# A change to a kernel

A Trainium2 kernel in raw Bass. Each change is traced through the code before it is run; then its result is given, and at the end why.

## The inputs

From the reference program:

~~~python
kernel_name = 'mk_lm_tower_d4_tok_ids512_r4_7ccc0a'
~~~

The reference program's inputs, by name, type and shape:

~~~text
x: int32 [8, 512]
L0_tok_conv_w: float32 [128, 8000, 3]
L0_attn_W_q: float32 [128, 128]
L0_attn_W_k: float32 [128, 128]
L0_attn_W_v: float32 [512, 128]
L0_attn_W_out: float32 [128, 512]
L0_ffn_gfc1_w: float32 [128, 128]
L0_ffn_gfc1_b: float32 [128]
L0_ffn_gfc2_w: float32 [8, 128]
L0_ffn_gfc2_b: float32 [8]
L0_ffn_W1: float32 [512, 128]
L0_ffn_b1: float32 [512]
L0_ffn_W2: float32 [128, 512]
L0_ffn_b2: float32 [128]
L0_ffn_ln_g: float32 [128]
L0_ffn_ln_b: float32 [128]
L0_ffn_tv_W1: float32 [8, 512, 128]
L0_ffn_tv_b1: float32 [8, 512]
L0_ffn_tv_W2: float32 [8, 128, 512]
L0_ffn_tv_b2: float32 [8, 128]
L0_ffn_tv_ln_g: float32 [8, 128]
L0_ffn_tv_ln_b: float32 [8, 128]
L1_attn_W_Q: float32 [128, 128]
L1_attn_W_K: float32 [128, 128]
L1_attn_W_V: float32 [128, 128]
L1_attn_W_G: float32 [128, 128]
L1_attn_W_O: float32 [128, 128]
L1_attn_gn_weight: float32 [128]
L1_attn_gn_bias: float32 [128]
L1_ffn_gate_weight: float32 [1, 128, 8]
L1_ffn_experts: float32 [8, 128, 128]
L2_attn_Wx: float32 [128, 64]
L2_attn_Wt: float32 [128, 64]
L2_attn_bt: float32 [64]
L2_attn_Wa: float32 [64, 1]
L2_attn_ba: float32 [1]
L2_ffn_router_w: float32 [8, 128]
L2_ffn_w_gate: float32 [8, 128, 256]
L2_ffn_w_up: float32 [8, 128, 256]
L2_ffn_w_down: float32 [8, 256, 128]
L3_attn_W: float32 [384, 128]
L3_attn_b: float32 [384]
L3_ffn_gate_w: float32 [64, 128]
L3_ffn_w1: float32 [64, 128, 64]
L3_ffn_w3: float32 [64, 128, 64]
L3_ffn_w2: float32 [64, 64, 128]
L3_ffn_sw1: float32 [128, 128]
L3_ffn_sw3: float32 [128, 128]
L3_ffn_sw2: float32 [128, 128]
~~~

## The kernel

This version passes the check below. Parts that the changes do not touch are left out, as marked.

~~~python
import numpy as np
import concourse.bass as bass
from concourse import mybir
from contextlib import ExitStack
F32 = mybir.dt.float32
I32 = mybir.dt.int32
U32 = mybir.dt.uint32
ALU = mybir.AluOpType
ACT = mybir.ActivationFunctionType
AX = mybir.AxisListType
P = 128
B, T, D = 8, 512, 128
NC_ = T // P
NT = B * NC_
# ... lines 15 to 18 left out
PAIRS = B // 2
LN_EPS = 1e-5
CE, CH, CAP = 64, 64, 256
ROUTE_SCALE = 2.5
class Layer(ExitStack):
# ... lines 24 to 26 left out
    def semaphore(self, name):
        self.sems.append(self.nc.alloc_semaphore(name))
        return self.sems[-1]
    def sb(self, name, shape, dtype=F32):
        return self.enter_context(self.nc.sbuf_tensor(name, shape, dtype))
# ... lines 32 to 35 left out
class Signal:
    def __init__(self, ctx, nc, name, per=0):
        self.sem = ctx.semaphore(name)
        self.per = per
    def at(self, i, k):
        return i * self.per + k
# ... lines 42 to 61 left out
class Memory:
    def __init__(self, ctx, nc, dram):
        self.ctx, self.nc, self.dram = ctx, nc, dram
# ... lines 65 to 69 left out
    def sb(self, name, shape, dtype=F32):
        return self.ctx.enter_context(self.nc.sbuf_tensor(name, shape, dtype))
    def load(self, layer, name):
# ... lines 73 to 75 left out
        s = layer.semaphore(f"loaded_{name}_{len(self.load_log)}")
# ... lines 77 to 79 left out
def token_conv(ctx, nc, m):
    gathered = [Signal(ctx, nc, f"tok_gathered{b}") for b in range(B)]
    ids_in = Signal(ctx, nc, "tok_ids_in")
    summed = Signal(ctx, nc, "tok_summed")
    copied = Signal(ctx, nc, "tok_copied")
    loads = [(n, *m.load(m.ctx, n)) for n in ("ident", "prev", "prev_edge", "next", "next_edge")]
    rest = [(n, *m.load(m.ctx, n)) for n in m.early]
    ids = m.sb("ids", [P, NT], I32)
    rows = m.big[:, 0:NT * TAPS * D].rearrange("p (n k) -> p n k", n=NT)
    with nc.Block() as block:
        @block.sync
        def _(sp):
            for _, t, s, src in loads + rest:
                sp.dma_start(t[:, :], src).then_inc(s, 16)
            sp.wait_ge(gathered[B - 1].sem, 16 * NC_)
            sp.dma_start(m.queues.rearrange("(n p r) d -> p n (r d)", p=P, r=4),
                         m.zeros[:, :].rearrange("p (o x) -> p o x", o=1).broadcast_to([P, CE * CAP // T + 4, T])).then_inc(m.queues_zero, 16)
        @block.gpsimd
        def _(pool):
            pool.dma_start(ids[:, :], m.dram["ids"]).then_inc(ids_in.sem, 16)
            pool.wait_ge(ids_in.sem, 16)
            for n in range(NT):
                pool.indirect_dma_start(
                    out=rows[:, n, :], out_offset=None, in_=m.dram["table"],
                    in_offset=bass.IndirectOffsetOnAxis(ap=ids[:, n:n + 1].bitcast(U32), axis=0),
                ).then_inc(gathered[n // NC_].sem, 16)
        @block.tensor
        def _(pe):
            for name, _, s, _ in loads:
                pe.wait_ge(s, 16)
            for b in range(B):
# ... lines 111 to 122 left out
                last.then_inc(summed.sem, 1)
        @block.vector
        def _(dve):
            for b in range(B):
                dve.wait_ge(summed.sem, b + 1)
                nc.vector.tensor_copy(m.h[:, b * NC_:(b + 1) * NC_, :],
                                      m.bank[b % 4][:, :].rearrange("p (c d) -> p c d", c=NC_)).then_inc(copied.sem, 1)
class Norm:
    def __init__(self, ctx, nc, m, tag, slots=(0, 1)):
# ... lines 132 to 137 left out
        self.ready = Signal(ctx, nc, tag + "_norm_ready", n)
# ... lines 139 to 155 left out
    def vector_scale(self, dve, i, src, out):
        nc, m = self.nc, self.m
        for k, s in enumerate(self.slots):
# ... lines 159 to 162 left out
            last.then_inc(self.ready.sem, 1)
# ... lines 164 to 167 left out
    def gpsimd(self, pool, i):
        for k, s in enumerate(self.slots):
            pool.wait_ge(self.var.sem, self.var.at(i, k + 1))
            self.nc.gpsimd.tensor_tensor(self.m.nrstd[s][:, :], self.m.nrstd[s][:, :], self.m.minus_half[:, 0:NC_],
                                         ALU.pow).then_inc(self.root.sem, 1)
def linear_attention(ctx, nc, m):
    S = range(2)
    sig = lambda name, per: Signal(ctx, nc, "la_" + name, per)
    norm = Norm(ctx, nc, m, "la")
# ... lines 177 to 187 left out
    XN, XT = m.XN, m.XT
    QT, KT, EX = m.t512a, m.t512b, m.t512c
    KM, A, V, KTOK, ST, OT = m.KM, m.A, m.V, m.KTOK, m.ST, m.OT
    w = m.w
    with nc.Block() as block:
# ... lines 193 to 275 left out
        def _(pe):
            for n in ("wq", "wk", "wv", "wout", "same_head"):
                pe.wait_ge(m.loaded[n], 16)
            with pe.Fori(0, PAIRS) as i:
                for s in S:
                    pe.wait_ge(norm.ready.sem, norm.ready.at(i, s + 1))
# ... lines 282 to 357 left out
def modulated_ffn(ctx, nc, m):
    S = range(2)
    sig = lambda name, per: Signal(ctx, nc, "mf_" + name, per)
# ... lines 361 to 366 left out
    tv1_in, tv2_in, w1_in, w2_in = (ctx.semaphore("loaded_" + n) for n in ("tv1", "tv2", "W1", "W2"))
# ... lines 368 to 379 left out
    norm, norm2 = Norm(ctx, nc, m, "mf"), Norm(ctx, nc, m, "mf2")
    xt_ps, xt_sb, gh_ps, gh_sb = sig("xt_ps", 2), sig("xt_sb", 2), sig("gh_ps", 2), sig("gh_sb", 2)
    gate_ps, gate_sb, small_ps, small_sb = sig("gate_ps", 0), sig("gate_sb", 0), sig("small_ps", 0), sig("small_sb", 0)
    gs_sb, xn_kept = sig("gs_sb", 2), sig("xn_kept", 32)
    XN = m.XN
# ... lines 385 to 387 left out
    over = lambda v, n=NC_: v.rearrange("p (o t) -> p o t", o=1).broadcast_to([P, n, v.shape[-1]])
    with nc.Block() as block:
        @block.sync
        def _(sp):
            for _, t, sem, src in late:
                sp.dma_start(t[:, :], src).then_inc(sem, 16)
            sp.dma_start(tv1[:, :, :].rearrange("p a t -> p (a t)"), m.dram["task_W1"]).then_inc(tv1_in, 16)
            sp.dma_start(tv2[:, :, :].rearrange("p a t -> p (a t)"), m.dram["task_W2"]).then_inc(tv2_in, 16)
            sp.dma_start(W1, m.dram["W1"]).then_inc(w1_in, 16)
            sp.dma_start(W2, m.dram["W2"]).then_inc(w2_in, 16)
            with sp.Fori(0, PAIRS) as i:
                for s in S:
                    sp.wait_ge(norm.ready.sem, norm.ready.at(i, s + 1))
                    sp.dma_start(m.XNA[:, bass.ds((2 * i + s) * NC_, NC_), :], XN[s][:, :, :]).then_inc(xn_kept.sem, 16)
        @block.vector
        def _(dve):
            with dve.Fori(0, PAIRS) as i:
# ... lines 405 to 407 left out
                dve.wait_ge(xn_kept.sem, xn_kept.at(i, 32))
# ... lines 409 to 411 left out
            nc.vector.tensor_scalar(gcol[:, :], m.bank[0][:, 0:B], 1.0 / T, w["gfc2_b"][:, 0:1], ALU.mult, ALU.add).then_inc(gate_sb.sem, 1)
# ... lines 413 to 417 left out
            nc.vector.tensor_tensor(b1m[:, :, :], m.bank[1][:, 0:G4 * B].rearrange("p (g b) -> p g b", g=G4),
                                    w["b1"][:, :].rearrange("p (g o) -> p g o", o=1).broadcast_to([P, G4, B]), ALU.add).then_inc(small_sb.sem, 1)
# ... lines 420 to 422 left out
            for sem in (m.loaded["gate_pad"], w1_in, w2_in):
                dve.wait_ge(sem, 16)
            with dve.Fori(0, PAIRS) as i:
# ... lines 426 to 442 left out
                for s in S:
                    dve.wait_ge(norm2.ready.sem, norm2.ready.at(i, s + 1))
# ... lines 445 to 479 left out
        def _(pe):
            pe.wait_ge(m.loaded["gfc1"], 16)
            with pe.Fori(0, PAIRS) as i:
                for s in S:
                    pe.wait_ge(norm.ready.sem, norm.ready.at(i, s + 1))
# ... lines 485 to 492 left out
            pe.wait_ge(gh_sb.sem, B)
            nc.tensor.matmul(m.bank[0][:, 0:B], w["gfc2_rep"][:, :], GH[:, :], start=True, stop=True).then_inc(gate_ps.sem, 1)
# ... lines 495 to 531 left out
def retention(ctx, nc, m):
    S = range(2)
    sig = lambda name, per: Signal(ctx, nc, "re_" + name, per)
    w = m.w
    late = [(n, *m.load(ctx, n)) for n in ("r_wq", "r_wk", "r_wv", "r_wg", "r_wo", "gn", "decay_q", "decay_k")]
    XN, XT, QT, KT, KM, KTOK, ST = m.XN, m.XT, m.t512a, m.t512b, m.KM, m.KTOK, m.ST
    G = [m.t512c[s][:, 0, :] for s in S]
    TH = [m.t512c[s][:, 1, :] for s in S]
    A = [m.big[:, s * 8 * T:(s + 1) * 8 * T].rearrange("p (a c t) -> p a c t", a=NH, c=NC_) for s in S]
    VP = [[m.big[:, (16 + 2 * s + par) * T:(17 + 2 * s + par) * T].rearrange("p (c n) -> p c n", c=NC_) for par in range(2)] for s in S]
    V = [m.big[:, (20 + s) * T:(21 + s) * T].rearrange("p (c n) -> p c n", c=NC_) for s in S]
    Y = [m.big[:, (22 + s) * T:(23 + s) * T] for s in S]
# ... lines 544 to 548 left out
    norm = Norm(ctx, nc, m, "re")
# ... lines 550 to 560 left out
    with nc.Block() as block:
# ... lines 562 to 566 left out
        def _(dve):
            for n in ("decay_q", "decay_k"):
                dve.wait_ge(m.loaded[n], 16)
            with dve.Fori(0, PAIRS) as i:
# ... lines 571 to 593 left out
                for s in S:
                    dve.wait_ge(y_sb.sem, y_sb.at(i, s + 1))
                    nc.vector.tensor_reduce(gsum[s][:, :], group(Y[s]), AX.X, ALU.add).then_inc(gstep.sem, 1)
# ... lines 597 to 599 left out
                for s in S:
                    dve.wait_ge(gstep.sem, gstep.at(i, 2 + s + 1))
                    nc.vector.tensor_tensor(group(Y[s]), group(Y[s]), wide(gsum[s][:, :]), ALU.subtract).then_inc(gstep.sem, 1)
                for s in S:
                    dve.wait_ge(sq_sb.sem, sq_sb.at(i, s + 1))
                    nc.vector.tensor_reduce(gvar[s][:, :], group(SQ[s]), AX.X, ALU.add).then_inc(gstep.sem, 1)
# ... lines 606 to 608 left out
                for s in S:
                    dve.wait_ge(root.sem, root.at(i, s + 1))
                    nc.vector.tensor_tensor(group(Y[s]), group(Y[s]), wide(gvar[s][:, :]), ALU.mult).then_inc(gn_sb.sem, 1)
# ... lines 612 to 623 left out
        def _(pool):
# ... lines 625 to 628 left out
            with pool.Fori(0, PAIRS) as i:
                norm.gpsimd(pool, i)
                for s in S:
                    pool.wait_ge(root_in.sem, root_in.at(i, s + 1))
                    nc.gpsimd.tensor_tensor(gvar[s][:, :], gvar[s][:, :], m.minus_half[:, 0:NC_ * NH], ALU.pow).then_inc(root.sem, 1)
        @block.scalar
        def _(act):
# ... lines 636 to 638 left out
            with act.Fori(0, PAIRS) as i:
# ... lines 640 to 662 left out
                for s in S:
                    act.wait_ge(tok_ps.sem, tok_ps.at(i, s + 1))
                    nc.scalar.copy(Y[s], m.bank[4 * s + 3][:, :]).then_inc(y_sb.sem, 1)
                for s in S:
                    act.wait_ge(gstep.sem, gstep.at(i, 4 + s + 1))
                    nc.scalar.activation(SQ[s], Y[s], ACT.Square).then_inc(sq_sb.sem, 1)
# ... lines 669 to 675 left out
        def _(pe):
            for n in ("r_wq", "r_wk", "r_wv", "r_wg", "r_wo"):
                pe.wait_ge(m.loaded[n], 16)
            with pe.Fori(0, PAIRS) as i:
                for s in S:
                    pe.wait_ge(norm.ready.sem, norm.ready.at(i, s + 1))
# ... lines 682 to 750 left out
def balanced_experts(ctx, nc, m):
    S = range(2)
    E, M, ITERS = 8, T // 8, 8
    BE = B * E
    sig = lambda name, per: Signal(ctx, nc, "be_" + name, per)
    w = m.w
    late = [(n, *m.load(ctx, n)) for n in ("gate_w", "experts", "later_expert")]
    XN, XT, XTA = m.XN, m.XT, m.XTA
# ... lines 759 to 771 left out
    norm = Norm(ctx, nc, m, "be")
# ... lines 773 to 779 left out
    with nc.Block() as block:
        @block.sync
        def _(sp):
# ... lines 783 to 788 left out
            sp.wait_ge(xt_kept.sem, 16 * B)
            sp.wait_ge(lg_sb.sem, B)
# ... lines 791 to 798 left out
        def _(dve):
# ... lines 800 to 810 left out
            dve.wait_ge(lg_sb.sem, B + 1)
            with dve.Fori(0, ITERS) as k:
                dve.wait_ge(col_ps.sem, col_ps.at(k, 1))
                nc.vector.tensor_reduce(colsum[:, :], m.bank[0][:, 0:NC_ * BE].rearrange("p (c n) -> p n c", c=NC_), AX.X, ALU.add).then_inc(step.sem, 1)
# ... lines 815 to 817 left out
                nc.vector.tensor_tensor(G.rearrange("p (c n) -> p c n", c=NC_), G.rearrange("p (c n) -> p c n", c=NC_),
                                        colsum[:, :].rearrange("p (o n) -> p o n", o=1).broadcast_to([P, NC_, BE]), ALU.mult).then_inc(step.sem, 1)
                dve.wait_ge(step.sem, step.at(k, 3))
                nc.vector.tensor_reduce(rowsum[:, :], GR, AX.X, ALU.add).then_inc(step.sem, 1)
# ... lines 822 to 824 left out
                nc.vector.tensor_tensor(GR, GR, rowsum[:, :].rearrange("p (n o) -> p n o", o=1).broadcast_to([P, NC_ * B, E]), ALU.mult).then_inc(col_in.sem, 1)
            chain = [0]
            def link(ins):
                chain[0] += 1
                ins.then_inc(pick.sem, 1)
                dve.wait_ge(pick.sem, chain[0])
# ... lines 831 to 854 left out
            with dve.Fori(0, PAIRS) as i:
                hs = [m.h[:, bass.ds((2 * i + s) * NC_, NC_), :] for s in S]
                for c in range(NC_):
# ... lines 858 to 866 left out
                    for s in S:
                        dve.wait_ge(yw_sb.sem, yw_sb.at(i, 2 * c + s + 1))
                        nc.vector.tensor_reduce(YR[s][:, c * D:(c + 1) * D], YW[s][:, 8 * (c % 2):8 * (c % 2) + 8, :].rearrange("p e d -> p d e"),
                                                AX.X, ALU.add).then_inc(yr_sb.sem, 1)
# ... lines 871 to 885 left out
        def _(pe):
            for n in ("gate_w", "experts", "later_expert"):
                pe.wait_ge(m.loaded[n], 16)
            with pe.Fori(0, PAIRS) as i:
                for s in S:
                    pe.wait_ge(norm.ready.sem, norm.ready.at(i, s + 1))
# ... lines 892 to 899 left out
            pe.wait_ge(lg_sb.sem, B + 1)
# ... lines 901 to 926 left out
class Top2:
    STEPS = 11
    def __init__(self, ctx, nc, m, tag, rows, E, per=1):
# ... lines 930 to 937 left out
    def vector(self, dve, i, values):
        nc, E, rows = self.nc, self.E, self.rows
        over = lambda v: v.rearrange("p (n o) -> p n o", o=1).broadcast_to([P, rows, E])
        n = [0]
        def link(ins):
            n[0] += 1
            ins.then_inc(self.step.sem, 1)
            dve.wait_ge(self.step.sem, self.step.at(i, n[0]))
# ... lines 946 to 955 left out
def attention_and_experts(ctx, nc, m):
    S = range(2)
# ... lines 958 to 965 left out
    XN, XT = m.XN, m.XT
    sig = lambda name, per: Signal(ctx, nc, "aa_" + name, per)
# ... lines 968 to 975 left out
    norm = Norm(ctx, nc, m, "aa")
# ... lines 977 to 980 left out
    E, H = 8, 256
# ... lines 982 to 986 left out
    sig = lambda name, per: Signal(ctx, nc, "rf_" + name, per)
    wgu = ctx.sb("rf_wgu", [P, E, 2 * H])
    wd = ctx.sb("rf_wd", [P, E, HB, D])
    wgu_in, wd_in = ctx.semaphore("loaded_wgu"), ctx.semaphore("loaded_wd")
# ... lines 991 to 1014 left out
    def summed(t):
# ... lines 1016 to 1018 left out
    with nc.Block() as block:
        @block.sync
        def _(sp):
            for _, t, sem, src in late:
                sp.dma_start(t[:, :], src).then_inc(sem, 16)
            sp.dma_start(wgu[:, :, :].rearrange("p e n -> p (e n)"), m.dram["wgu"]).then_inc(wgu_in, 16)
            sp.dma_start(wd[:, :, :, :].rearrange("p e a d -> p (e a d)"), m.dram["wdown"]).then_inc(wd_in, 16)
            sp.wait_ge(ones_in.sem, 1)
            with sp.Fori(0, PAIRS) as i:
                for s in S:
                    sp.wait_ge(norm.ready.sem, norm.ready.at(i, s + 1))
                    sp.dma_start(XA[:, bass.ds((2 * i + s) * NC_, NC_), 0:D], XN[s][:, :, :]).then_inc(xa_kept.sem, 16)
# ... lines 1031 to 1040 left out
        def _(dve):
# ... lines 1042 to 1064 left out
            def mixture(j, t):
# ... lines 1066 to 1076 left out
                if t == 26:
                    dve.wait_ge(lg_sb.sem, lg_sb.at(j, 1))
                    top.vector(dve, j, lg[:, :, :])
                    nc.vector.tensor_tensor(e2[:, :], top.v[:, 1, :], top.v[:, 0, :], ALU.subtract).then_inc(e2_in.sem, 1)
# ... lines 1081 to 1195 left out
        def _(pe):
# ... lines 1197 to 1211 left out
            def mixture(j, t):
                for s in S:
                    if t == 15 + 4 * s:
                        pe.wait_ge(norms[s].ready.sem, norms[s].ready.at(j, 1))
# ... lines 1216 to 1273 left out
            with pe.Fori(0, PAIRS) as i:
                for s in S:
                    pe.wait_ge(norm.ready.sem, norm.ready.at(i, s + 1))
# ... lines 1277 to 1300 left out
def batch_attention(ctx, nc, m):
    S = range(2)
    sig = lambda name, per: Signal(ctx, nc, "ba_" + name, per)
# ... lines 1304 to 1317 left out
    XN, XT = m.XN, m.XT
    norm = Norm(ctx, nc, m, "ba")
# ... lines 1320 to 1325 left out
    with nc.Block() as block:
# ... lines 1327 to 1335 left out
        def _(dve):
            dve.wait_ge(m.loaded["b_b"], 16)
            with dve.Fori(0, NC_) as c:
# ... lines 1339 to 1344 left out
                for l in range(L + 1):
                    if l < L:
                        if l >= 4:
                            dve.wait_ge(sc.sem, sc.at(c, l - 3))
                        nc.vector.tensor_tensor(PR[l % 4], K3, q_of(l).rearrange("p (o x) -> p o x", o=1).broadcast_to([P, L, D]), ALU.mult).then_inc(pr.sem, 1)
                    if l:
                        dve.wait_ge(pr.sem, pr.at(c, l))
                        nc.vector.tensor_reduce(SC[:, (l - 1) * L * NH:l * L * NH], PR[(l - 1) % 4].rearrange("p m (h x) -> p (m h) x", x=DH),
                                                AX.X, ALU.add).then_inc(sc.sem, 1)
                n = [0]
                def link(ins):
                    n[0] += 1
                    ins.then_inc(st.sem, 1)
                    dve.wait_ge(st.sem, st.at(c, n[0]))
# ... lines 1359 to 1363 left out
                nc.vector.tensor_tensor(lmh(SC), lmh(SC), wide_m(mx[:, :]), ALU.subtract).then_inc(ex_in.sem, 1)
# ... lines 1365 to 1372 left out
                for l in range(L + 1):
# ... lines 1374 to 1379 left out
                    if l:
                        dve.wait_ge(pv.sem, pv.at(c, l))
                        nc.vector.tensor_reduce(O[:, l - 1, :], PR[(l - 1) % 4].rearrange("p m x -> p x m"), AX.X, ALU.add).then_inc(ov.sem, 1)
# ... lines 1383 to 1395 left out
        def _(pe):
            pe.wait_ge(m.loaded["b_w"], 16)
            with pe.Fori(0, NC_) as c:
                for s in S:
                    pe.wait_ge(norm.ready.sem, norm.ready.at(c, s + 1))
                    for k in range(NC_):
                        last = nc.tensor.transpose(m.bank[4 * s][:, k * P:(k + 1) * P], XN[s][:, k, :], w["ident"][:, :])
                    last.then_inc(xt_ps.sem, 1)
# ... lines 1404 to 1409 stand in the diff
    w = m.w
    late = [(n, *m.load(ctx, n)) for n in ("c_gate", "ramp", "earlier", "spare", "sw1", "sw3", "sw2")]
    R8 = 2 * NC_
    XN, XT = m.XN, m.XT
    sc = ctx.sb("cr_sc", [P, R8, CE])
    M = ctx.sb("cr_m", [P, R8, CE])
# ... lines 1416 to 1430 stand in the diff
    with nc.Block() as block:
        @block.sync
# ... lines 1433 to 1452 stand in the diff
            dve.wait_ge(based.sem, 1)
            for n in ("ramp", "spare"):
                dve.wait_ge(m.loaded[n], 16)
            with dve.Fori(0, PAIRS) as i:
                hs = [m.h[:, bass.ds((2 * i + s) * NC_, NC_), :] for s in S]
                norm.vector(dve, i, hs, [XN[s] for s in S])
# ... lines 1459 to 1465 left out
                nc.vector.tensor_copy(CU[:, 0, :], base[:, :]).then_inc(cu.sem, 1)
                nc.vector.tensor_tensor(M[:, :, :], top.oh[0][:, :, :], top.oh[1][:, :, :], ALU.add).then_inc(cu.sem, 1)
                for n in range(R8):
                    dve.wait_ge(cu.sem, cu.at(i, n + 2))
                    last = nc.vector.tensor_tensor(CU[:, n + 1, :] if n + 1 < R8 else base[:, :], CU[:, n, :], M[:, n, :], ALU.add)
                    last.then_inc(cu.sem, 1)
                dve.wait_ge(cu.sem, cu.at(i, R8 + 2))
                nc.vector.tensor_tensor(vsum[:, :], top.v[:, 0, :], top.v[:, 1, :], ALU.add).then_inc(cu_sb.sem, 1)
# ... lines 1474 to 1481 left out
                def link(ins):
                    n[0] += 1
                    ins.then_inc(pst.sem, 1)
                    dve.wait_ge(pst.sem, pst.at(i, n[0]))
                dve.wait_ge(pos_ps.sem, pos_ps.at(i, 1))
                count = m.bank[5][:, :].rearrange("p (n e) -> p n e", e=CE)
                for k in range(2):
                    link(nc.vector.tensor_tensor(top.oh[k][:, :, :], top.oh[k][:, :, :], count, ALU.mult))
                    link(nc.vector.tensor_reduce(pos[:, k, :], top.oh[k][:, :, :], AX.X, ALU.add))
                link(nc.vector.tensor_scalar(val[:, :, :], pos[:, :, :], float(CAP), None, ALU.is_lt))
                link(nc.vector.tensor_scalar(slot[:, :, :], top.r[:, :, :], -float(CAP), float(CE * CAP), ALU.mult, ALU.add))
                link(nc.vector.tensor_tensor(slot[:, :, :], slot[:, :, :], pos[:, :, :], ALU.add))
# ... lines 1494 to 1500 stand in the diff
                nc.vector.tensor_tensor(m.place[:, bass.ds(i, 1), :].rearrange("p o (k n) -> p (o k) n", k=2), slot[:, :, :], val[:, :, :], ALU.mult).then_inc(kept.sem, 1)
                nc.vector.tensor_tensor(m.share[:, bass.ds(i, 1), :].rearrange("p o (k n) -> p (o k) n", k=2), top.v[:, :, :],
                                        vsum[:, :].rearrange("p (o n) -> p o n", o=1).broadcast_to([P, 2, R8]), ALU.mult).then_inc(kept.sem, 1)
                for s in S:
                    dve.wait_ge(y_ps.sem, y_ps.at(i, s + 1))
                    nc.vector.scalar_tensor_tensor(hs[s], OUT(s)[:, :].rearrange("p (c d) -> p c d", c=NC_), 0.5, hs[s], ALU.mult, ALU.add).then_inc(h_sb.sem, 1)
# ... lines 1507 to 1513 stand in the diff
                for s in S:
                    act.wait_ge(xt_ps.sem, xt_ps.at(i, s + 1))
                    nc.scalar.copy(XT[s][:, :], m.bank[4 * s][:, :]).then_inc(xt_sb.sem, 1)
                act.wait_ge(lg_ps.sem, lg_ps.at(i, 1))
# ... lines 1518 to 1522 left out
        def _(pe):
            for name in ("c_gate", "earlier", "sw1", "sw3", "sw2"):
                pe.wait_ge(m.loaded[name], 16)
            with pe.Fori(0, PAIRS) as i:
                for s in S:
                    pe.wait_ge(norm.ready.sem, norm.ready.at(i, s + 1))
# ... lines 1529 to 1531 left out
                for s in S:
                    pe.wait_ge(xt_sb.sem, xt_sb.at(i, s + 1))
                    for c in range(NC_):
                        n = s * NC_ + c
                        last = nc.tensor.matmul(m.bank[1][:, n * CE:(n + 1) * CE], XT[s][:, c * P:(c + 1) * P], w["c_gate"][:, :], start=True, stop=True)
# ... lines 1537 to 1540 left out
                pe.wait_ge(cu_sb.sem, cu_sb.at(i, 1))
                flat = lambda v: v.rearrange("p n e -> p (n e)")
                nc.tensor.matmul(m.bank[5][:, :], w["earlier"][:, :], flat(M[:, :, :]), start=True, stop=False)
                nc.tensor.matmul(m.bank[5][:, :], w["ones"][:, 0:P], flat(CU[:, 0:R8, :]), start=False, stop=True).then_inc(pos_ps.sem, 1)
                for s in S:
                    pe.wait_ge(a_sb.sem, a_sb.at(i, s + 3))
                    for c in range(NC_):
# ... lines 1548 to 1564 stand in the diff
    AT = [m.t512c[s][:, 0, 0:2 * P] for s in S]
    x_in = [sig(f"x_in{u}", 16) for u in range(UN)]
    y_out = [sig(f"y_out{u}", 16) for u in range(UN)]
    x_free, xt_ps, xt_sb, gu_ps, th_sb, a_sb = (sig(n, UN) for n in ("x_free", "xt_ps", "xt_sb", "gu_ps", "th_sb", "a_sb"))
    aa_sb, at_ps, at_sb, y_ps, y_sb = (sig(n, UN) for n in ("aa_sb", "at_ps", "at_sb", "y_ps", "y_sb"))
# ... lines 1570 to 1574 left out
    rows = lambda t, k: t[bass.ds(k * (2 * CAP), 2 * CAP), :].rearrange("(n p) d -> p n d", p=P)
    nd = lambda v: v.rearrange("p (n d) -> p n d", d=D)
    mark = ctx.sb("ce_mark", [P, UN])
    y_free = sig("y_free", UN)
    ROOM = 2
# ... lines 1580 to 1587 stand in the diff
                    sp.dma_start(nd(X[u]), rows(m.queues, i * UN + u)).then_inc(x_in[u].sem, 16)
        @block.gpsimd
        def _(pool):
            nc.gpsimd.memset(m.pool_fence[:, 0:1], 0.0).then_inc(x_free.sem, UN)
            nc.gpsimd.memset(m.pool_fence[:, 1:2], 0.0).then_inc(y_free.sem, UN)
            with pool.Fori(0, NI) as i:
                for u in range(UN + 2):
                    if u < UN:
                        pool.wait_ge(y_sb.sem, y_sb.at(i, u + 1))
                        pool.dma_start(rows(m.results, i * UN + u), nd(Y[u])).then_inc(y_out[u].sem, 16)
                    if u >= 2:
                        v = u - 2
                        pool.wait_ge(y_out[v].sem, y_out[v].at(i, 16))
                        nc.gpsimd.tensor_tensor(mark[:, v:v + 1], m.minus_half[:, 0:1], m.minus_half[:, 0:1], ALU.mult).then_inc(y_free.sem, 1)
# ... lines 1602 to 1604 left out
        def _(dve):
            with dve.Fori(0, NI) as i:
                def last_part(u):
                    dve.wait_ge(y_ps.sem, y_ps.at(i, u + 1))
                    dve.wait_ge(y_free.sem, y_free.at(i, u + 1))
                    nc.vector.tensor_scalar(acf(Y[u]), YP(u)[:, :].rearrange("p (c a f) -> p a c f", a=2, c=QC), 0.5, None, ALU.mult).then_inc(y_sb.sem, 1)
                for u in range(UN):
# ... lines 1612 to 1614 left out
                    nc.vector.scalar_tensor_tensor(th, th, 1.0, gu[:, :, :, 0:CH], ALU.add, ALU.mult).then_inc(a_sb.sem, 1)
# ... lines 1616 to 1624 left out
                dve.wait_ge(at_ps.sem, at_ps.at(i, UN))
        @block.scalar
        def _(act):
            with act.Fori(0, NI) as i:
                for u in range(UN + 2):
# ... lines 1630 to 1634 left out
                    if 1 <= u <= UN:
# ... lines 1636 to 1639 left out
                        nc.scalar.activation(TH[v % 2][:, 0:2 * QC * CH].rearrange("p (a f) -> p a f", f=CH),
                                             GU(v)[:, :].rearrange("p (a f) -> p a f", f=2 * CH)[:, :, 0:CH], ACT.Tanh, scale=0.5).then_inc(th_sb.sem, 1)
                    if 2 <= u:
                        v = u - 2
                        act.wait_ge(at_ps.sem, at_ps.at(i, v + 1))
                        if v >= ROOM:
                            act.wait_ge(y_ps.sem, y_ps.at(i, v - ROOM + 1))
                        nc.scalar.copy(AT[v % 2], AP_(v)[:, 0:QC * P]).then_inc(at_sb.sem, 1)
# ... lines 1648 to 1655 stand in the diff
                        pe.wait_ge(x_in[u].sem, x_in[u].at(i, 16))
                        if u >= ROOM:
                            pe.wait_ge(xt_sb.sem, xt_sb.at(i, u - ROOM + 1))
                        for n in range(2 * QC):
                            last = nc.tensor.transpose(XP(u)[:, n * P:(n + 1) * P], X[u][:, n * P:(n + 1) * P], w["ident"][:, :])
                        last.then_inc(xt_ps.sem, 1)
                    if 1 <= u <= UN:
# ... lines 1663 to 1682 left out
                    if 3 <= u:
                        v = u - 3
                        pe.wait_ge(at_sb.sem, at_sb.at(i, v + 1))
                        if v >= ROOM:
                            pe.wait_ge(y_sb.sem, y_sb.at(i, v - ROOM + 1))
                        wp = w2[:, bass.ds(i * UN + v, 1), :].rearrange("p o n -> p (o n)")
                        for c in range(QC):
                            last = nc.tensor.matmul(YP(v)[:, c * 2 * D:(c + 1) * 2 * D], AT[v % 2][:, c * P:(c + 1) * P], wp, start=True, stop=True)
# ... lines 1691 to 1744 stand in the diff
    m.nmv = [m.sb(f"nmv{s}", [P, NC_, 2]) for s in range(2)]
    m.nrstd = [m.sb(f"nrstd{s}", [P, NC_]) for s in range(2)]
    m.fence = m.sb("fence", [P, 2])
    m.pool_fence = m.sb("pool_fence", [P, 2])
    m.minus_half = m.sb("minus_half", [P, 64])
    m.XN = [m.sb(f"XN{s}", [P, NC_, D]) for s in range(2)]
# ... lines 1751 to 1754 left out
    m.KM = [m.sb(f"KM{s}", [P, NH, T]) for s in range(2)]
    m.A = [m.big[:, s * 4 * T:(s + 1) * 4 * T].rearrange("p (a c t) -> p a c t", a=4, c=NC_) for s in range(2)]
    o = 8 * T
    m.V = [m.big[:, o + s * 4 * T:o + (s + 1) * 4 * T].rearrange("p (c n) -> p c n", c=NC_) for s in range(2)]
    o = 16 * T
    m.OT = [m.big[:, o + s * 4 * T:o + (s + 1) * 4 * T].rearrange("p (g n) -> p g n", g=NC_) for s in range(2)]
    m.XNA = m.big[:, 0:8 * T].rearrange("p (n d) -> p n d", d=D)
    m.XTA = m.big[:, 8 * T:16 * T]
    m.KTOK = [m.sb(f"KTOK{s}", [P, 3, D]) for s in range(2)]
    m.ST = [m.sb(f"ST{s}", [P, 3, T]) for s in range(2)]
def build(nc, dram, out, upto=None):
    whole = Layer(nc)
    with whole:
        m = Memory(whole, nc, dram)
        workspace(m)
# ... lines 1770 to 1777 stand in the diff
        with nc.Block() as block:
            @block.gpsimd
            def _(pool):
                nc.gpsimd.memset(m.minus_half[:, :], -0.5)
                nc.gpsimd.memset(m.zeros[:, :], 0.0)
# ... lines 1783 to 1786 left out
        if upto is not None:
            stored = whole.semaphore("stored")
            with nc.Block() as block:
                @block.sync
                def _(sp):
# ... lines 1792 to 1798 stand in the diff
    out = dict(shape_constants())
    out["ids"] = row(a["x"].reshape(NT, P).T)
    out["table"] = row(a["L0_tok_conv_w"].transpose(1, 2, 0).reshape(VOCAB, TAPS * D))
    out["wq"] = row(a["L0_attn_W_q"].T)
    out["wk"] = row(a["L0_attn_W_k"].T)
    out["wv"] = row(a["L0_attn_W_v"].T)
    out["wout"] = row(a["L0_attn_W_out"].T.reshape(NC_, P, D).transpose(1, 0, 2).reshape(P, NC_ * D))
    E, R = 8, 16
    rep = lambda x: row(np.repeat(x, R, axis=-1))
    spread = lambda x: row(np.concatenate([x[:, None, :], np.zeros((E, R - 1, x.shape[1]), x.dtype)], axis=1).reshape(P, -1))
    out["gfc1"] = row(a["L0_ffn_gfc1_w"].T)
# ... lines 1810 to 1817 left out
    zeros = np.zeros((P - 1 - E, 2 * D), np.float32)
# ... lines 1819 to 1837 left out
    later = (p[:, None] // 8 == q[None] // 8) & (p[:, None] > q[None])
# ... lines 1839 to 1841 left out
    out["a_bt"] = row(np.tile(a["L2_attn_bt"], 2).reshape(P, 1))
    wa = np.zeros((P, 62), np.float32)
    wa[0:64, 30], wa[64:128, 31] = a["L2_attn_Wa"][:, 0], a["L2_attn_Wa"][:, 0]
    out["a_wa"] = wa
    out["a_ba"] = row(np.tile(a["L2_attn_ba"], P).reshape(P, 1))
    out["router"] = row(a["L2_ffn_router_w"].T)
    out["ramp"] = row(np.tile(np.arange(64, 0, -1, dtype=np.float32), (P, 1)))
    out["wgu"] = row(np.concatenate([a["L2_ffn_w_gate"], a["L2_ffn_w_up"]], axis=2).transpose(1, 0, 2).reshape(P, -1))
    out["wdown"] = row(a["L2_ffn_w_down"].reshape(8, 2, P, D).transpose(2, 0, 1, 3).reshape(P, -1))
    qkv = lambda x: x.reshape((NH, 3, DH) + x.shape[1:]).swapaxes(0, 1).reshape(x.shape)
    out["b_w"] = row(qkv(a["L3_attn_W"]).T)
    out["b_b"] = row(np.tile(qkv(a["L3_attn_b"]), (P, 1)))
    out["c_gate"] = row(a["L3_ffn_gate_w"].T)
    out["earlier"] = row((p[:, None] < p[None, :]).astype(np.float32))
    out["spare"] = row((CE * CAP + np.arange(16)[None, :] * P + p[:, None]).astype(np.float32))
    for n in ("sw1", "sw3", "sw2"):
        out[n] = row(a["L3_ffn_" + n])
    out["w13"] = row(np.concatenate([a["L3_ffn_w1"], a["L3_ffn_w3"]], axis=2).transpose(1, 0, 2).reshape(P, -1))
    w2 = a["L3_ffn_w2"].reshape(CE // 2, 2, CH, D)
    pairs = np.zeros((2, CH, CE // 2, 2, D), w2.dtype)
    for e in range(2):
        pairs[e, :, :, e] = w2[:, e].transpose(1, 0, 2)
    out["w2_pairs"] = pairs.reshape(P, -1)
    return out
def kernel(**inputs):
# ... lines 1867 to 1869 left out
    arrays, dram = {}, {}
    for name, a in laid_out(inputs).items():
        arrays["in_" + name] = a
        dram[name] = nc.dram_tensor("in_" + name, a.shape, mybir.dt.from_np(a.dtype), kind="ExternalInput").ap()
# ... lines 1874 to 1877 left out
~~~

## The check

Each version is built for the chip and then run in the instruction-level simulator with its race detector on. The run must end, and the outputs must be finite and agree with the reference within bounds. A version can fail by a data race, a semaphore race, a deadlock, NaN or inf, wrong values, a read of memory that it has not written, or a refusal by the build. The simulator fills memory that was never written with NaN and refuses most reads of bytes that still belong to an earlier tile. The race detector takes semaphore waits and drains, with what follows from them, as order. Queue order serves between TensorE's matmuls and transposes, except in the row-tile case below; on another engine it does not order a compute instruction's write after an earlier compute instruction's read, whatever the distance. It also counts as data races, when nothing orders them, two engines on one PSUM bank and 32-partition quadrant, reads included; two matmuls from different row tiles of one tiling mode into one bank and quadrant; and two Pool instructions in which different Q7 cores both read or both write the same 16 partitions, the cores being counted from each operand's start partition. A wait on an engine's compute instruction covers its earlier compute instructions. Most reads of SBUF or PSUM bytes last written under another tensor's name are refused, padding included.

## Change 1, to the kernel above

~~~diff
--- before.py
+++ after.py
@@ -1404,6 +1404,15 @@
                 pe.wait_ge(xt_sb.sem, xt_sb.at(c, 2))
                 for l in range(L):
                     nc.tensor.matmul(m.bank[l][:, 0:3 * D], XT[l // 4][:, (l % 4) * P:(l % 4 + 1) * P], w["b_w"][:, :], start=True, stop=True).then_inc(ft_ps.sem, 1)
+def capacity_mixture(ctx, nc, m):
+    m.w13 = ctx.sb("w13", [P, CE, 2 * CH])
+    m.w13_in, m.w2_in = ctx.semaphore("loaded_w13"), ctx.semaphore("loaded_w2")
+    m.w2 = m.big[:, NT * D:NT * D + CE // 2 * 2 * D].rearrange("p (q n) -> p q n", n=2 * D)
+    m.place = ctx.sb("place", [P, PAIRS, 4 * NC_])
+    m.share = ctx.sb("share", [P, PAIRS, 4 * NC_])
+    capacity_routing(ctx, nc, m)
+    capacity_experts(ctx, nc, m)
+    capacity_combine(ctx, nc, m)
 def capacity_routing(ctx, nc, m):
     S = range(2)
     sig = lambda name, per: Signal(ctx, nc, "cr_" + name, per)
@@ -1416,15 +1425,16 @@
     CU = ctx.sb("cr_cu", [P, R8 + 1, CE])
     base = ctx.sb("cr_base", [P, CE])
     pos, val, slot, alt = (ctx.sb("cr_" + n, [P, 2, R8]) for n in ("pos", "val", "slot", "alt"))
-    sidx = ctx.sb("cr_sidx", [P, 2, R8], I32)
+    sidx = ctx.sb("cr_sidx", [P, PAIRS, 2 * R8], I32)
+    XNA = m.big[:, 0:NT * D].rearrange("p (n d) -> p n d", d=D)
     vsum = ctx.sb("cr_vsum", [P, R8])
     SG = [m.t512a[s] for s in S]
     norm = Norm(ctx, nc, m, "cr")
     top = Top2(ctx, nc, m, "cr", R8, CE)
     xt_ps, xt_sb, lg_ps, ex_sb, one = sig("xt_ps", 2), sig("xt_sb", 2), sig("lg_ps", 1), sig("ex_sb", 1), sig("one", 2)
     g_ps, u_ps, th_sb, a_sb, y_ps, h_sb = sig("g_ps", 2), sig("u_ps", 2), sig("th_sb", 2), sig("a_sb", 4), sig("y_ps", 2), sig("h_sb", 2)
-    cu, cu_sb, pos_ps, pst, idx_sb, kept, scattered = sig("cu", R8 + 2), sig("cu_sb", 1), sig("pos_ps", 1), sig("pst", 13), sig("idx_sb", 1), sig("kept", 2), sig("scattered", 16 * 2 * R8)
-    based = sig("based", 0)
+    cu, cu_sb, pos_ps, pst, idx_sb, kept, scattered = sig("cu", R8 + 2), sig("cu_sb", 1), sig("pos_ps", 1), sig("pst", 13), sig("idx_sb", 1), sig("kept", 2), sig("scattered", 0)
+    based, xn_kept = sig("based", 0), sig("xn_kept", 32)
     G = lambda s: m.bank[2 + 4 * s]
     U = lambda s: m.bank[3 + 4 * s]
     OUT = lambda s: m.bank[4 * s]
@@ -1433,20 +1443,29 @@
         def _(sp):
             for _, t, sem, src in late:
                 sp.dma_start(t[:, :], src).then_inc(sem, 16)
+            sp.dma_start(m.w13[:, :, :].rearrange("p e n -> p (e n)"), m.dram["w13"]).then_inc(m.w13_in, 16)
+            sp.dma_start(m.w2.rearrange("p q n -> p (q n)"), m.dram["w2_pairs"]).then_inc(m.w2_in, 16)
+            with sp.Fori(0, PAIRS) as i:
+                for s in S:
+                    sp.wait_ge(norm.ready.sem, norm.ready.at(i, s + 1))
+                    sp.dma_start(XNA[:, bass.ds((2 * i + s) * NC_, NC_), :], XN[s][:, :, :]).then_inc(xn_kept.sem, 16)
         @block.gpsimd
         def _(pool):
             nc.gpsimd.memset(base[:, :], 0.0).then_inc(based.sem, 1)
             pool.wait_ge(m.queues_zero, 16)
-            with pool.Fori(0, PAIRS) as i:
-                norm.gpsimd(pool, i)
-                pool.wait_ge(idx_sb.sem, idx_sb.at(i, 1))
-                nc.gpsimd.tensor_tensor(m.pool_fence[:, 0:1], m.minus_half[:, 0:1], m.minus_half[:, 0:1], ALU.mult)
+            norm.gpsimd(pool, 0)
+            for i in range(PAIRS):
+                pool.wait_ge(xn_kept.sem, 32 * (i + 1))
+                pool.wait_ge(idx_sb.sem, i + 1)
                 for s in S:
                     for c in range(NC_):
                         for k in range(2):
+                            q = k * R8 + s * NC_ + c
                             pool.indirect_dma_start(
-                                out=m.queues, out_offset=bass.IndirectOffsetOnAxis(ap=sidx[:, k, s * NC_ + c:s * NC_ + c + 1].bitcast(U32), axis=0),
-                                in_=XN[s][:, c, :], in_offset=None).then_inc(scattered.sem, 16)
+                                out=m.queues, out_offset=bass.IndirectOffsetOnAxis(ap=sidx[:, i, q:q + 1].bitcast(U32), axis=0),
+                                in_=XNA[:, (2 * i + s) * NC_ + c, :], in_offset=None).then_inc(scattered.sem, 16)
+                    if s == 0 and i < PAIRS - 1:
+                        norm.gpsimd(pool, i + 1)
             pool.wait_ge(scattered.sem, 16 * 2 * NT)
         @block.vector
         def _(dve):
@@ -1494,7 +1513,7 @@
                 link(nc.vector.tensor_tensor(alt[:, :, :], slot[:, :, :], w["spare"][:, :].rearrange("p (k n) -> p k n", k=2), ALU.subtract))
                 link(nc.vector.tensor_tensor(alt[:, :, :], alt[:, :, :], val[:, :, :], ALU.mult))
                 link(nc.vector.tensor_tensor(alt[:, :, :], alt[:, :, :], w["spare"][:, :].rearrange("p (k n) -> p k n", k=2), ALU.add))
-                nc.vector.tensor_copy(sidx[:, :, :], alt[:, :, :]).then_inc(idx_sb.sem, 1)
+                nc.vector.tensor_copy(sidx[:, bass.ds(i, 1), :].rearrange("p o (k n) -> p (o k) n", k=2), alt[:, :, :]).then_inc(idx_sb.sem, 1)
                 link(nc.vector.tensor_scalar(vsum[:, :], vsum[:, :], 1e-20, None, ALU.add))
                 link(nc.vector.reciprocal(vsum[:, :], vsum[:, :]))
                 link(nc.vector.scalar_tensor_tensor(top.v[:, :, :], top.v[:, :, :], ROUTE_SCALE, val[:, :, :], ALU.mult, ALU.mult))
@@ -1507,7 +1526,7 @@
                 dve.wait_ge(h_sb.sem, h_sb.at(i, 2))
                 dve.wait_ge(kept.sem, kept.at(i, 2))
                 dve.wait_ge(idx_sb.sem, idx_sb.at(i, 1))
-                dve.wait_ge(scattered.sem, scattered.at(i, 16 * 2 * R8))
+                dve.wait_ge(xn_kept.sem, xn_kept.at(i, 32))
         @block.scalar
         def _(act):
             with act.Fori(0, PAIRS) as i:
@@ -1548,17 +1567,15 @@
                         last = nc.tensor.matmul(OUT(s)[:, c * P:(c + 1) * P], SG[s][:, c * P:(c + 1) * P], w["sw2"][:, :], start=True, stop=True)
                     last.then_inc(y_ps.sem, 1)
 def capacity_experts(ctx, nc, m):
-    UN = 4
+    UN = 8
     NI = CE // 2 // UN
     S = range(2)
     sig = lambda name, per: Signal(ctx, nc, "ce_" + name, per)
     w = m.w
-    w13_in, w2_in = ctx.semaphore("loaded_w13"), ctx.semaphore("loaded_w2")
-    w13 = ctx.sb("ce_w13", [P, CE, 2 * CH])
-    w2 = m.big[:, 0:CE // 2 * 2 * D].rearrange("p (q n) -> p q n", n=2 * D)
+    w13, w2 = m.w13, m.w2
     QC = CAP // P
-    X = [m.KM[0][:, 2 * u:2 * u + 1, :].rearrange("p o t -> p (o t)") for u in range(UN)]
-    Y = [m.KM[1][:, 2 * u:2 * u + 1, :].rearrange("p o t -> p (o t)") for u in range(UN)]
+    X = [m.KM[0][:, u, :] for u in range(UN)]
+    Y = [m.KM[1][:, u, :] for u in range(UN)]
     XT = [m.XT[s] for s in S]
     TH = [m.t512a[s] for s in S]
     AA = [m.t512b[s] for s in S]
@@ -1580,8 +1597,6 @@
     with nc.Block() as block:
         @block.sync
         def _(sp):
-            sp.dma_start(w13[:, :, :].rearrange("p e n -> p (e n)"), m.dram["w13"]).then_inc(w13_in, 16)
-            sp.dma_start(w2.rearrange("p q n -> p (q n)"), m.dram["w2_pairs"]).then_inc(w2_in, 16)
             with sp.Fori(0, NI) as i:
                 for u in range(UN):
                     sp.wait_ge(x_free.sem, x_free.at(i, u + 1))
@@ -1648,8 +1663,8 @@
                 act.wait_ge(y_ps.sem, y_ps.at(i, UN))
         @block.tensor
         def _(pe):
-            pe.wait_ge(w13_in, 16)
-            pe.wait_ge(w2_in, 16)
+            pe.wait_ge(m.w13_in, 16)
+            pe.wait_ge(m.w2_in, 16)
             with pe.Fori(0, NI) as i:
                 for u in range(UN + 3):
                     if u < UN:
@@ -1691,54 +1706,45 @@
                         last.then_inc(y_ps.sem, 1)
                 pe.wait_ge(y_sb.sem, y_sb.at(i, UN))
 def capacity_combine(ctx, nc, m):
-    U2 = range(2)
-    sig = lambda name, per: Signal(ctx, nc, "cc_" + name, per)
-    idx = [ctx.sb(f"cc_idx{u}", [P, 2, NC_], I32) for u in U2]
-    share = [ctx.sb(f"cc_share{u}", [P, 2, NC_]) for u in U2]
-    Y = [m.KM[u][:, 0:2, :].rearrange("p k (c d) -> p k c d", c=NC_) for u in U2]
-    idx_sb, summed, first, fenced = sig("idx_sb", 4), sig("summed", 2), sig("first", 2), sig("fenced", 2)
-    got = [sig(f"got{u}", 16 * 2 * NC_) for u in U2]
-    stored = [sig(f"stored{u}", 16) for u in U2]
+    R8 = 2 * NC_
+    sig = lambda name: Signal(ctx, nc, "cc_" + name)
+    idx = ctx.sb("cc_idx", [P, PAIRS, 2 * R8], I32)
+    Y = [m.KM[b // 2 % 2][:, 4 * (b % 2):4 * (b % 2) + 2, :].rearrange("p k (c d) -> p k c d", c=NC_) for b in range(4)]
+    idx_sb, summed, first = sig("idx_sb"), sig("summed"), sig("first")
+    got = [sig(f"got{b}") for b in range(B)]
+    stored = sig("stored")
     with nc.Block() as block:
         @block.sync
         def _(sp):
-            with sp.Fori(0, PAIRS) as i:
-                for u in U2:
-                    sp.wait_ge(summed.sem, summed.at(i, u + 1))
-                    sp.dma_start(m.out[bass.ds(2 * i + u, 1), :, :].rearrange("o (c p) d -> p (o c) d", p=P),
-                                 m.h[:, bass.ds((2 * i + u) * NC_, NC_), :]).then_inc(stored[u].sem, 16)
-            for u in U2:
-                sp.wait_ge(stored[u].sem, 16 * PAIRS)
+            for b in range(B):
+                sp.wait_ge(summed.sem, b + 1)
+                sp.dma_start(m.out[b, :, :].rearrange("(c p) d -> p c d", p=P), m.h[:, b * NC_:(b + 1) * NC_, :]).then_inc(stored.sem, 16)
+            sp.wait_ge(stored.sem, 16 * B)
         @block.gpsimd
         def _(pool):
-            with pool.Fori(0, PAIRS) as i:
-                for u in U2:
-                    pool.wait_ge(idx_sb.sem, idx_sb.at(i, 2 * u + 2))
-                    nc.gpsimd.tensor_tensor(m.pool_fence[:, u:u + 1], m.minus_half[:, 0:1], m.minus_half[:, 0:1], ALU.mult).then_inc(fenced.sem, 1)
-                    for c in range(NC_):
-                        for k in range(2):
-                            pool.indirect_dma_start(
-                                out=Y[u][:, k, c, :], out_offset=None, in_=m.results,
-                                in_offset=bass.IndirectOffsetOnAxis(ap=idx[u][:, k, c:c + 1].bitcast(U32), axis=0)).then_inc(got[u].sem, 16)
+            pool.wait_ge(idx_sb.sem, 1)
+            for b in range(B):
+                if b >= 4:
+                    pool.wait_ge(summed.sem, b - 3)
+                for c in range(NC_):
+                    for k in range(2):
+                        q = k * R8 + b % 2 * NC_ + c
+                        pool.indirect_dma_start(
+                            out=Y[b % 4][:, k, c, :], out_offset=None, in_=m.results,
+                            in_offset=bass.IndirectOffsetOnAxis(ap=idx[:, b // 2, q:q + 1].bitcast(U32), axis=0)).then_inc(got[b].sem, 16)
         @block.vector
         def _(dve):
-            with dve.Fori(0, PAIRS) as i:
-                for u in U2:
-                    kc = lambda t: t[:, bass.ds(i, 1), :].rearrange("p o (k n) -> p (o k) n", k=2)[:, :, u * NC_:(u + 1) * NC_]
-                    nc.vector.tensor_copy(idx[u][:, :, :], kc(m.place)).then_inc(idx_sb.sem, 1)
-                    nc.vector.tensor_copy(share[u][:, :, :], kc(m.share)).then_inc(idx_sb.sem, 1)
-                for u in U2:
-                    dve.wait_ge(idx_sb.sem, idx_sb.at(i, 2 * u + 2))
-                    dve.wait_ge(got[u].sem, got[u].at(i, 16 * 2 * NC_))
-                    for k in range(2):
-                        for c in range(NC_):
-                            h = m.h[:, bass.ds((2 * i + u) * NC_ + c, 1), :].rearrange("p o d -> p (o d)")
-                            last = nc.vector.scalar_tensor_tensor(h, Y[u][:, k, c, :], share[u][:, k, c:c + 1], h, ALU.mult, ALU.add)
-                        last.then_inc((first if k == 0 else summed).sem, 1)
-                        if k == 0:
-                            dve.wait_ge(first.sem, first.at(i, u + 1))
-                dve.wait_ge(summed.sem, summed.at(i, 2))
-                dve.wait_ge(fenced.sem, fenced.at(i, 2))
+            nc.vector.tensor_copy(idx[:, :, :], m.place[:, :, :]).then_inc(idx_sb.sem, 1)
+            for b in range(B):
+                dve.wait_ge(got[b].sem, 16 * 2 * NC_)
+                for k in range(2):
+                    for c in range(NC_):
+                        q = k * R8 + b % 2 * NC_ + c
+                        h = m.h[:, b * NC_ + c, :]
+                        last = nc.vector.scalar_tensor_tensor(h, Y[b % 4][:, k, c, :], m.share[:, b // 2, q:q + 1], h, ALU.mult, ALU.add)
+                    last.then_inc((summed if k else first).sem, 1)
+                    if k == 0:
+                        dve.wait_ge(first.sem, b + 1)
 def workspace(m):
     m.big = m.sb("big", [P, 12288 + 0])
     m.nstat = [m.sb(f"nstat{s}", [P, NC_, 6]) for s in range(2)]
@@ -1770,8 +1776,6 @@
         m.out = out
         m.queues = nc.dram_tensor("queues", (CE * CAP + 16 * P, D), F32).ap()
         m.results = nc.dram_tensor("results", (CE * CAP, D), F32).ap()
-        m.place = m.sb("place", [P, PAIRS, 4 * NC_])
-        m.share = m.sb("share", [P, PAIRS, 4 * NC_])
         m.zeros = m.sb("zeros", [P, T])
         m.queues_zero = whole.semaphore("queues_zero")
         m.early = ["ones", "causal", "same_head", "head_col", "state_mask", "wq", "wk", "wv", "wout"]
@@ -1792,7 +1796,7 @@
                     sp.dma_start(out.rearrange("b (c p) d -> p (b c) d", p=P), m.h[:, :, :]).then_inc(stored, 16)
                     sp.wait_ge(stored, 16)
 LAYERS = [token_conv, linear_attention, modulated_ffn, retention, balanced_experts, attention_and_experts,
-          batch_attention, capacity_routing, capacity_experts, capacity_combine]
+          batch_attention, capacity_mixture]
 def laid_out(inputs):
     a = {k: np.asarray(v) for k, v in inputs.items()}
     row = lambda x: np.ascontiguousarray(x)
~~~

### Trace

1. Diff in order.
- `capacity_mixture` is new: one `ctx` for routing, experts and combine. It allocates `w13`, `place`, `share` and two load semaphores; `m.w2` is a view of `big`.
- Routing: `sidx` becomes `[P, PAIRS, 16]`, `XNA` is `big` 0:4096, `xn_kept` is new and `scattered` has per=0.
- Routing sync loads `w13`, `w2` and copies XN to XNA.
- Routing Pool is unrolled and `norm.gpsimd` moves; the fence goes.
- DVE writes one `sidx` row per trip; its last wait changes from `scattered` to `xn_kept`.
- Experts: UN goes from 4 to 8, X and Y take every KM row, loads are removed.
- Combine: unrolled over `b`, four Y buffers, one `idx`, `got[b]`.
- `place` and `share` leave `build`; LAYERS shrinks.

2. Views of `big`. NT*D = 32*128 = 4096, and w2 has 32*256 = 8192 elements. w2 is therefore 4096:12288 of 12288, and XNA is 0:4096. They are disjoint, exactly fill the tensor, and both carry the name `big`.

3. Does XNA receive XN before XN is overwritten? sync waits `norm.ready.at(i, s + 1)` and starts two copies, 32 counts per pair. DVE ends the trip with `xn_kept.at(i, 32)`: 32, 64, 96, 128. The next trip's norm writes XN only after that, so the removed `scattered` wait is no longer needed for XN. Pair i+1 copies cannot start before the count is full at 32(i+1), so Pool's `32 * (i + 1)` cannot be met by a mixture. The Trainium skill's DMA page warns about two DMAs sharing a semaphore below the full count; here the full count is awaited.

4. Index layout. DVE writes `p o (k n) -> p (o k) n` with n = 8. Pool reads q = k*8 + s*4 + c: 0 for the first, 5 for s=1,c=1,k=0, 15 for the last. `idx_sb` reaches i+1 from one DVE write per trip. Each pair has its own row, so no WAR on `sidx` remains. The fence wrote only `pool_fence` and incremented nothing in routing, so no waiter loses an increment.

5. Can Pool and DVE wait on each other? Pool does norm 0, then pair 0 waits for XNA and index, issues 8 scatters, does norm 1, then 8 more. Norm 1 needs DVE's variance of trip 1, which needs trip 0's `h_sb`, `kept`, `idx_sb` and `xn_kept`, none supplied by the later Pool work. For i=3 the nested norm is skipped. Four norm calls are made. No cycle.

6. Do scatters of different pairs write one DRAM row? Kept tokens use expert base plus a running count from `base`, so their rows are distinct across pairs. Tokens past CAP use `w["spare"]`, row 16384 + q*128 + p, with no i. Formerly DVE waited for `scattered` before the next pair's indices; now pair 1's scatters can be in flight beside pair 0's. If token (q,p) overflows in two pairs, both write the same spare row with nothing between them, which the skill's DMA page says no queue orders. This needs an expert above 256 assignments. The total is 4096*2 = 8192 over 64 experts, 128 on average, so overflow needs twice the mean, and a collision needs two overflows at one (q,p). Overflow also comes mainly in later pairs, as `base` accumulates. The gate data are not printed, so the suspicion stays open but conditional. Spare rows are never read by experts, whose rows stop at 32*512 = 16384, so values are safe.

7. Completion. 4*2*4*2 = 64 scatters give 1024, equal to `16 * 2 * NT` = 16*64. Pool waits before the block ends.

8. Weights. w13 and w2 loads begin in routing and only PE waits for them in experts, on `m.w13_in` and `m.w2_in` at 16. Those semaphores and `w13` belong to the shared `ctx`, and `w2` is a view of `big`, so they live until combine ends.

9. UN = 8. NI = 32/8 = 4, groups i*8+u run 0 to 31. X is KM[0] rows 0 to 7, 512 elements each, matching 512 queue rows as p by 4 by 128. Priming `x_free` and `y_free` by UN gives 8; trip 1, u=0 waits 9, met only after the first release. `y_out[v].at(i, 16)` has one DMA per trip. `mark` has eight columns. The parity buffers TH and AT keep their two-deep waits, and trip ends wait for UN counts, 8, 16, 24, 32. The bank lambdas at 1570 to 1574 are left out.

10. Combine buffers. Y: b=0 KM0 rows 0:2, b=1 KM0 4:6, b=2 KM1 0:2, b=3 KM1 4:6; disjoint. b=4 waits summed 1, b=7 waits summed 4: each is the last reader of that slot. `got[b]` receives 8*16 = 128, the awaited value. `idx_sb` at 1 covers the whole index copy. X loads and Y stores of experts were awaited by PE (`x_in`) and Pool (`y_out`).

11. Combine arithmetic. h is `[P, D]`; the scalar `m.share[:, b // 2, q:q + 1]` is `[P, 1]` fp32 written in routing under the same name. The k=1 update waits `first` at b+1, so it reads the finished k=0 sum. sync stores after `summed` b+1, then waits 128 = 16*8. Dropped picks have place 0 and share 0.

12. Space. w13 is 8192*4 = 32 KiB and now coexists with routing tensors such as sc, M (2 KiB each) and CU (2.25 KiB). Several workspace sizes are left out, so the total cannot be formed. Semaphore totals of the joined layer are also only partly printed.

13. Weighing. All deterministic counts, slots and layouts close. The riskiest new access is the pair-overlapping scatter: for kept tokens the running `base` closes it; for spare rows only the absence of two coinciding overflows does. With capacity at twice the mean that collision is not certain, so a pass is forecast, with a DRAM data race as the chief alternative.

Verdict before the run: it passes the check (chance of passing: 61 in 100).

### Result

The version failed with a data race.

~~~text
RaceCondition: Single-core race (core 0)
WRITE(queues) without proper synchronization with prior op WRITE(queues) that updates cr_scattered to 496, but this WRITE only waited on cr_scattered >= 0 since its last clear or decrement (20 increments before that are not counted). Both are SDMA packets (numbered per (queue, engine) ring, over the whole run, in the order their producers registered them): prior is packet #63 on SWDGE queue 0 (qPoolDynamic) engine 9; current is packet #79 on SWDGE queue 0 (qPoolDynamic) engine 9: same ring (engine 9), but no packet from #63 up to (not including) #79 carries DMB or WB, and a bit on the later pa [cut]
Prior Instruction I-14776 :  PL DMACopy out=[dt.float32@queues_set:[[128, 18432], [1, 128]]] in=[dt.float32@big_set+1920:[[12288, 128], [1, 128]], dt.uint32@cr_sidx_set+23:[[64, 128], [1, 1]], R[Pool_last_index_14774]] queue=qPoolDynamic mode=Copy oob_is_err=True cce_op=AluOpType.bypass single_packet=False ant_dge_precooked=False  update:S[cr_scattered]+=16
Current Instruction I-14830 :  PL DMACopy out=[dt.float32@queues_set:[[128, 18432], [1, 128]]] in=[dt.float32@big_set+2944:[[12288, 128], [1, 128]], dt.uint32@cr_sidx_set+39:[[64, 128], [1, 1]], R[Pool_last_index_14828]] queue=qPoolDynamic mode=Copy oob_is_err=True cce_op=AluOpType.bypass single_packet=False ant_dge_precooked=False  update:S[cr_scattered]+=16
~~~

## Trying a fix

Step 6 found this fault. Both messages' scatters have q = 7: `cr_sidx` +23 is pair 1, +39 pair 2, with `big` blocks 15 and 23. Count 496 is scatter 31. A token overflowing in both pairs names one spare row. A Pool wait between pairs must supply the order; the message is cut.

~~~diff
--- before.py
+++ after.py
@@ -1458,4 +1458,6 @@
                 pool.wait_ge(xn_kept.sem, 32 * (i + 1))
                 pool.wait_ge(idx_sb.sem, i + 1)
+                if i:
+                    pool.wait_ge(scattered.sem, 16 * 2 * R8 * i)
                 for s in S:
                     for c in range(NC_):
~~~

Before pair i, Pool now waits for 256 * i, the full sum of every earlier scatter, so no partial counts can pass it and equal spare rows are ordered. The 16 scatters of one pair have different q. Norm i + 1 still runs halfway through pair i, and DVE keeps no scatter wait, so no cycle arises. The remaining risk is a hidden fault in the experts or combine, whose eight-unit loop rests partly on left-out lines. Chance of passing: 80 in 100.

The patched version passed the check.

The pass confirms that order between pairs removes the race and that the count closes; this version was not run on a chip. The 16 scatters of one pair still have no wait between them and pass, so the check goes by the rows written and not by the whole of `queues`. "A token overflowing in both pairs" is false: the pairs hold different tokens, whose picks share q and p. The wait also orders kept rows, which never coincide, so scatters of different pairs no longer overlap. Spare rows of their own per pair, in `w["spare"]` and `queues`, with the shape of the copy that zeroes `queues` to match, would keep that overlap.

## Why change 1 failed

The deciding rule is the message's: on one ring a write after an earlier write has no order unless a barrier bit or a completion wait lies between. The Trainium skill's DMA page agrees. DVE's old trip-end wait, `scattered.at(i, 16 * 2 * R8)`, protected the spare rows. By the code, the collision changes no output on a chip (not run), and neither does the patch: the experts read only the first 32*512 = 16384 rows, and `place` and `share` are zero for dropped picks.

The trace in hindsight. Step 6 found the collision and its missing order, then step 13 set it aside as "not certain". The trace reasoned from the average of 128 picks per expert and "two overflows at one (q,p)", assuming balance without support: the inputs are not printed, and no printed line balances `c_gate`.

The printed sizes made coincidence cheap. A pair has 16*128 = 2048 cells, so if overflows fell independently at a rate of 5 percent in each of two pairs, about five cells would coincide. One shared cell fails the check.

"Overflow also comes mainly in later pairs" gave false comfort: the report likely shows overflow already in pair 1. After two pairs there are 4096 picks, 64 per expert on average, so some expert would have passed four times that mean. Whether overflow occurs depends on the data, but the spare rows and the `val` mask both showed that the code provides for it.

To carry over. When a change drops a completion wait between iterations of indirect scatters, check that every destination row, dummy overflow rows included, differs between the iterations that can now overlap, or that another wait orders the writes to it; rows that nobody reads still count as a race to this checker.
